# A change to a kernel

A Trainium2 kernel in raw Bass. Each change is traced through the code before it is run; then its result is given, and at the end why.

## The inputs

From the reference program:

~~~python
kernel_name = 'mk_vit_tower_postln_d1_tok_img768_r4_71e3e2'
~~~

The reference program's inputs, by name, type and shape:

~~~text
x: float32 [16, 3, 96, 96]
L0_tok_Wp: float32 [192, 768]
L0_tok_bp: float32 [192]
L0_attn_w_qkv: float32 [192, 2304]
L0_attn_w_out: float32 [768, 192]
L0_attn_b_out: float32 [192]
L0_ffn_Wqk: float32 [192, 384]
L0_ffn_bqk: float32 [384]
L0_ffn_Wv: float32 [3, 192, 64]
L0_ffn_bv: float32 [3, 64]
L0_ffn_conv_w: float32 [64, 1, 3]
L0_ffn_conv_b: float32 [64]
L0_ffn_glob: float32 [4, 64]
L0_ffn_pos_bias: float32 [64, 64]
L0_ffn_Wg1: float32 [192, 32]
L0_ffn_bg1: float32 [32]
L0_ffn_Wg2: float32 [32, 3]
L0_ffn_bg2: float32 [3]
L0_ffn_Wp: float32 [192, 192]
L0_ffn_bp: float32 [192]
~~~

## The kernel

This version passes the check below. Parts that the changes do not touch are left out, as marked.

~~~python
from contextlib import ExitStack
import concourse.bass as bass
from concourse import mybir
F32 = mybir.dt.float32
F32R = mybir.dt.float32r
BF16 = mybir.dt.bfloat16
ALU = mybir.AluOpType
ACT = mybir.ActivationFunctionType
AX = mybir.AxisListType
IMAGES, TOK, SLOT = 16, 36, 64
GROUPS, GI = 2, 8
GT = GI * TOK
DIM, NCH = 192, 2
DUP = 256
PATCH, PK = 768, 6
PAIRS, HD = 6, 64
SCALE = 0.125
WINDOW_SIDE = 32
NEG = -1.0e30
C_IDENT, C_CAUSAL, C_OUTSIDE, C_EPS, C_MEAN = 0, 128, 164, 165, 166
C_END = C_MEAN + 128
B_TOK, B_OUT, B_FFN, B_QK, B_CONVW, B_CONVB, B_G1 = 0, 2, 4, 6, 10, 13, 14
B_END = 15
F_GATE = 512
F_VAL = F_GATE + 128
F_PROJ = F_VAL + DIM
F_END = F_PROJ + DUP
X_PIECES = [slice(0, 1), slice(1, 2), slice(2, 4), slice(4, 6)]
X_LATER = [slice(0, 3), slice(3, 6)]
QK_PIECES = [slice(0, 1), slice(1, 2), slice(2, 4), slice(4, 6)]
WARM_UP = 20
TILE_IMAGES = [(0, 3), (3, 6), (6, 8)]
TILES = len(TILE_IMAGES)
ROWS = 3 * TOK
FV_TILES = [(0, 1), (2,)]
KEYS = TOK + 1
QK_RING = 3
ENTRIES = ([("attn", g, p) for g in range(GROUPS) for p in range(PAIRS)]
           + [("ffn", g, p) for g in range(GROUPS) for p in range(2)])
ENTRY_OF = {e: n for n, e in enumerate(ENTRIES)}
PE_ORDER = """
em 0, em 1, em 2, em 3, em 4, em 5, em 6, qk 0, em 7, em 8, em 9, qk 1, s 0, v 0 0, s 1, em 10, em 11
v 0 1, t 0, qk 2, v 0 2, s 2, t 1, qk 3, rows 0, s 3, pv 0, qk 4, v 1 0, t 2, qk 5, pv 1, s 4, v 1 1, pv 2
s 5, v 1 2, t 3, qk 6, pv 3, t 4, qk 7, s 6, t 5, pv 4, s 7, qk 8, pv 5, outa 0 0, outb 0 0, t 6, s 8
outa 0 1, outb 0 1, outa 0 2, outb 0 2, pv 6, qk 9, t 7, tr 0, s 9, qk 10, t 8, pv 7, s 10, gate 0, t 9
qk 11, fv 0 0, s 11, t 10, pv 8, pv 9, fv 0 1, lg 0, pv 10, t 11, outa 1 0, pv 11, outa 1 1, outb 1 0
outb 1 1, outa 1 2, outb 1 2, qk 12, tr 1, s 12, qk 13, gate 1, s 13, t 12, qk 14, lg 1, pv 12, t 13
fv 1 0, qk 15, pv 13, s 14, s 15, fv 1 1, res2 0 0, one2 0 0, out2 0 0, res2 0 1, one2 0 1, out2 0 1, t 14
res2 0 2, one2 0 2, out2 0 2, pv 14, t 15, tr2 0, res2 1 0, pv 15, res2 1 1, one2 1 0, one2 1 1, out2 1 0
out2 1 1, res2 1 2, one2 1 2, out2 1 2, tr2 1
"""
ACT_ORDER = """
xs 0, xs 1, xs 2, xs 3, xs 4, xs 5, wq 0, xs 6, xs 7, xs 8, hh 0, wq 1, xs 9, xs 10, cq 0, wv 0, cq 1
xs 11, wq 2, ex 0, ex 1, cv 0 0, wq 3, wq 4, cv 0 1, cq 2, sp 0, cv 0 2, hh 1, wq 5, sp 1, cq 3, ex 2
br 0, cq 4, oh 0, cv 1 0, wo 0, ex 3, oh 1, cq 5, sp 2, oh 2, ex 4, cv 1 1, cv 1 2, sp 3, cq 6, ex 5, sp 4
oh 3, cq 7, ex 6, oh 4, sp 5, cq 8, ex 7, oh 5, sp 6, rs 0 0, rs 0 1, wf 0, rs 0 2, ex 8, cq 9, oh 6, h1 0
sp 7, cq 10, ex 9, sp 8, cg 0, sp 9, ex 10, oh 7, cq 11, oh 8, ex 11, sp 10, oh 9, oh 10, sp 11, ge 0
oh 11, rs 1 0, rs 1 1, rs 1 2, cq 12, h1 1, ex 12, cq 13, cg 1, ex 13, sp 12, cq 14, ge 1, sp 13, oh 12
oh 13, cq 15, ex 14, ex 15, rs2 0 0, sp 14, rs2 0 1, rs2 0 2, sp 15, fin 0, oh 14, oh 15, rs2 1 0, rs2 1 1
rs2 1 2, fin 1
"""
DVE_ORDER = """
xs 0, xs 1, xs 2, xs 3, xs 4, xs 5, xs 6, hl 0, xs 7, xs 8, xs 9, wv 0, im 0, xs 10, sh 0, xs 11, sh 1
nm 0, nm 1, hl 1, sh 2, br 0, pm 0, nm 2, sh 3, ol 0, nm 3, ol 1, sh 4, sh 5, ol 2, nm 4, nm 5, sh 6, ol 3
nm 6, ol 4, sh 7, ol 5, st 0 0, nm 7, ap 0 0, st 0 1, sh 8, ap 0 1, st 0 2, ap 0 2, nm 8, h1 0, ol 6, sh 9
nm 9, sh 10, nm 10, ol 7, cf 0 0, sh 11, ol 8, nm 11, cf 0 1, ol 9, ol 10, gd 0, ol 11, st 1 0, st 1 1
ap 1 0, ap 1 1, st 1 2, ap 1 2, cn 12, h1 1, sh 12, nm 12, sh 13, nm 13, gd 1, cn 14, ol 12, ol 13, sh 14
cf 1 0, nm 14, sh 15, st2 0 0, cf 1 1, st2 0 1, nm 15, st2 0 2, ap2 0 0, ap2 0 1, ap2 0 2, ol 14, fin 0
ol 15, st2 1 0, st2 1 1, st2 1 2, ap2 1 0, ap2 1 1, ap2 1 2, fin 1
"""
def steps_of(order):
    return [(w[0], *map(int, w[1:])) for w in (t.split() for t in order.replace("\n", ",").split(",")) if w]
PE_STEPS, ACT_STEPS, DVE_STEPS = steps_of(PE_ORDER), steps_of(ACT_ORDER), steps_of(DVE_ORDER)
def vit_tower(nc, x_t, tok_w, w_qk, w_v, w_out, f_w, f_g2, f_bv, pos_bias, biases, consts, bf_consts, out_t):
    with ExitStack() as ctx:
        def sb(name, shape, dt=F32):
            return ctx.enter_context(nc.sbuf_tensor(name, shape, dt))
        def sem(name):
            return ctx.enter_context(nc.semaphore(name))
# ... lines 80 to 85 left out
        wqk_f = sb("wqk_f", [128, PAIRS, NCH, 256])
# ... lines 87 to 95 left out
        ffn_hi = sb("ffn_hi", [128, NCH, F_END], F32R)
# ... lines 97 to 116 left out
        qc_t = sb("qc_t", [HD, GI, TOK])
        v_t = [sb("v_t", [128, TILES, PATCH])[:],
               x_f[:].rearrange("p g k t -> p (g k t)")[:, 0:TILES * PATCH].rearrange("p (j d) -> p j d", d=PATCH)]
        fv_t = wv_f[:].rearrange("p c (j d) -> p (c j) d", d=DIM)
        d_t = sb("d_t", [128, 2, GI, KEYS])
        p_t = sb("p_t", [128, 2, GT])
        pt_t = sb("pt_t", [ROWS, 2, TILES, 2, 3, TOK])
        image_t = sb("image_t", [ROWS, 3])
        mx_t = sb("mx_t", [128, n_seq, GI])
        sm_t = sb("sm_t", [128, n_seq, 3, GI])
        o_hi = x_hi
        o_lo = x_lo
        y_hi, y_lo = (t[:].rearrange("p k d -> p (k d)")[:, 0:GROUPS * 2 * GT].rearrange(
            "p (g c t) -> p g c t", g=GROUPS, c=2) for t in (tw_hi, tw_lo))
        ones_f = sb("ones_f", [128, 128])
        ones_r = sb("ones_r", [128, ROWS], F32R)
        ident_r = sb("ident_r", [128, 128], F32R)
        diag = sb("diag", [128, 2, DIM])
        rows_r = sb("rows_r", [128, 2, DIM], F32R)
        ln_st = sb("ln_st", [ROWS, TILES, 6])
        ln_mv = sb("ln_mv", [ROWS, TILES, 2])
        ln_ln = sb("ln_ln", [ROWS, TILES, 1])
        ln_rs = sb("ln_rs", [ROWS, TILES, 1])
        g1_t = sb("g1_t", [33, GI, SLOT])
        conv_b = sb("conv_b", [HD, 1])
        spare = wqk_f[:].rearrange("p a c d -> p (a c d)")
        n_gm, n_gs = GROUPS * 5 * GI * 3, GROUPS * 6 * GI
        gm = spare[:, 0:n_gm].rearrange("p (g z i e) -> p g z i e", g=GROUPS, z=5, e=3)
        gs = spare[:, n_gm:n_gm + n_gs].rearrange("p (g z i) -> p g z i", g=GROUPS, z=6)
        tok_t = spare[0:ROWS, 1024:1024 + 256 * TILES].rearrange("p (t d) -> p t d", d=256)
        wgt = sb("wgt", [128, GROUPS, 2, GI])
        out_s = tw_f[:].rearrange("p k d -> p (k d)")[:, 0:GROUPS * NCH * GT].rearrange(
            "p (g c t) -> p g c t", g=GROUPS, c=NCH)
        proj = [ctx.enter_context(nc.psum_tensor(f"proj{i}", [128, 512], F32)) for i in range(3)]
        score = [ctx.enter_context(nc.psum_tensor(f"score{i}", [128, 512], F32)) for i in range(2)]
        trans = ctx.enter_context(nc.psum_tensor("trans", [128, TILES, 2, SLOT], F32))
        outp = [ctx.enter_context(nc.psum_tensor(f"outp{i}", [128, 512], F32)) for i in range(2)]
        embed_bank = [score, outp]
        ld_const, ld_wv, ld_wo, ld_ffn, ld_small = (sem(s) for s in ("ld_const", "ld_wv", "ld_wo", "ld_ffn", "ld_small"))
        ld_x = [[sem(f"ld_x{g}{n}") for n in range(len(pieces))] for g, pieces in enumerate((X_PIECES, X_LATER))]
        ld_tok = [sem(f"ld_tok{n}") for n in range(len(X_PIECES))]
        ld_qk = [sem(f"ld_qk{n}") for n in range(len(QK_PIECES))]
        ld_bias = sem("ld_bias")
        st_out, zeros_s = sem("st_out"), sem("zeros_s")
        zeroed, band_s = sem("zeroed"), sem("band_s")
        tok_hi, tok_lo, x_hi_s, x_lo_s = (sem(s) for s in ("tok_hi", "tok_lo", "x_hi_s", "x_lo_s"))
        qk_hi, qk_lo, wv_hi_s, wv_lo_s, wo_hi_s, wo_lo_s = (
            sem(s) for s in ("qk_hi", "qk_lo", "wv_hi_s", "wv_lo_s", "wo_hi_s", "wo_lo_s"))
        posmask_s, image_s, conv_b_s = sem("posmask_s"), sem("image_s"), sem("conv_b_s")
        ffn_hi_s, ffn_lo_s, h1_hi_s, h1_lo_s = (sem(s) for s in ("ffn_hi_s", "ffn_lo_s", "h1_hi_s", "h1_lo_s"))
        embedded = sem("embedded")
        h_hi_s, h_lo_s = sem("h_hi_s"), sem("h_lo_s")
        diag_s, ident_s, rows_hi_s, rows_s = (sem(s) for s in ("diag_s", "ident_s", "rows_hi_s", "rows_s"))
        projected, summed = sem("projected"), sem("summed")
        scored = sem("scored")
        transposed = sem("transposed")
        attended = sem("attended")
        q_s, k_s, taps_s = sem("q_s"), sem("k_s"), sem("taps_s")
        v_s = sem("v_s")
        shifted, exped, normed, split = (sem(s) for s in ("shifted", "exped", "normed", "split"))
        o_hi_s, o_lo_s = sem("o_hi_s"), sem("o_lo_s")
        var_s, log_s, rstd_s, tok_s = (sem(s) for s in ("var_s", "log_s", "rstd_s", "tok_s"))
        g1_s, gate_exp, gate_exp2, gated, conv_s, fv_s = (
            sem(s) for s in ("g1_s", "gate_exp", "gate_exp2", "gated", "conv_s", "fv_s"))
        gate_d, gate_g = sem("gate_d"), sem("gate_g")
        outs_a, outs_d = sem("outs_a"), sem("outs_d")
        dve_chain = sem("dve_chain")
        uses, freed_by, ready = {}, [], {}
        v_order = [w[1:] for w in ACT_STEPS if w[0] == "cv"]
        fv_order = [w[1:] for w in DVE_STEPS if w[0] == "cf"]
        norms = [(w[0][2:], w[1], w[2]) for w in DVE_STEPS if w[0] in ("ap", "ap2")]
        stats = [(w[0][2:], w[1], w[2]) for w in DVE_STEPS if w[0] in ("st", "st2")]
        turns = [(w[0][2:], w[1]) for w in PE_STEPS if w[0] in ("tr", "tr2")]
        sums = [(w[0][4:] if w[0] == "outb" else "2", w[1], w[2]) for w in PE_STEPS if w[0] in ("outb", "out2")]
        n_projected = 0
        def plan(kind, key, freed):
            nonlocal n_projected
            uses[(kind, key)] = len(freed_by)
            freed_by.append(freed)
            if kind not in ("out", "out2"):
                n_projected += 1
                ready[(kind, key)] = n_projected
        for w in PE_STEPS:
            kind, key = w[0], w[1:] if len(w) > 2 else w[1]
            if kind == "qk":
                plan("q", key, (q_s, key + 1) if ENTRIES[key][0::2] != ("ffn", 0) else (taps_s, ENTRIES[key][1] + 1))
                plan("k", key, (k_s, key + 1))
            elif kind == "v":
                for half in range(2):
                    plan("v", (*key, half), (v_s, 2 * v_order.index(key) + half + 1))
            elif kind == "outa":
                plan("out", key, (tok_s, norms.index(("", *key)) + 1))
            elif kind == "res2":
                plan("out2", key, (tok_s, norms.index(("2", *key)) + 1))
            elif kind == "tr":
                for c in range(NCH):
                    plan(kind, (key, c), (h1_lo_s, NCH * key + c + 1))
            elif kind == "tr2":
                plan(kind, (key, 0), (outs_a, key + 1))
                plan(kind, (key, 1), (outs_d, key + 1))
            elif kind == "rows":
                plan(kind, key, (rows_s, 1))
            elif kind == "gate":
                plan("g1", key, (g1_s, key + 1))
            elif kind == "fv":
                plan("fv", key, (fv_s, fv_order.index(key) + 1))
            elif kind == "lg":
                plan("lg", key, (gate_d, key + 1))
        def bank(kind, key):
            return proj[uses[(kind, key)] % 3]
        def hcols(t, g, c):
            return t[:, c, GT * g:GT * g + GT]
        def htile(h, c, g, t):
            first, last = TILE_IMAGES[t]
            return h[:, c, GT * g + TOK * first:GT * g + TOK * last]
        def by_image(ap):
            return ap.rearrange("p (i t) -> p i t", t=TOK)
        def by_key(n):
            width = KEYS if ENTRIES[n][0] == "attn" else TOK
            return score[n % 2][:, 0:GI * KEYS].rearrange("p (i t) -> p i t", t=KEYS), width
        def tile_rows(t):
            return TOK * (TILE_IMAGES[t][1] - TILE_IMAGES[t][0])
        def tile_cols(t):
            return slice(TOK * TILE_IMAGES[t][0], TOK * TILE_IMAGES[t][1])
        def piece_of(g, k):
            return [n for n, ks in enumerate((X_PIECES, X_LATER)[g]) if ks.start <= k < ks.stop][0]
        ZEROED = 8
        block = ctx.enter_context(nc.Block())
        @block.sync
        def _(sp):
            for n, ks in enumerate(X_PIECES):
                sp.dma_start(tw_f[:, ks], tok_w[:, ks]).then_inc(ld_tok[n], 16)
                sp.dma_start(x_f[:, 0, ks], x_t[:, 0, ks]).then_inc(ld_x[0][n], 16)
            sp.dma_start(bias[:], biases).then_inc(ld_bias, 16)
            sp.dma_start(wqk_f[:, QK_PIECES[0]], w_qk[:, QK_PIECES[0]]).then_inc(ld_qk[0], 16)
            sp.dma_start(x_f[:, 1, X_LATER[0]], x_t[:, 1, X_LATER[0]]).then_inc(ld_x[1][0], 16)
            sp.dma_start(wqk_f[:, QK_PIECES[1]], w_qk[:, QK_PIECES[1]]).then_inc(ld_qk[1], 16)
            sp.dma_start(x_f[:, 1, X_LATER[1]], x_t[:, 1, X_LATER[1]]).then_inc(ld_x[1][1], 16)
            sp.dma_start(bfc[:], bf_consts).then_inc(ld_const, 16)
            sp.dma_start(const[:], consts).then_inc(ld_const, 16)
            sp.dma_start(wv_f[:], w_v).then_inc(ld_wv, 16)
            for n in (2, 3):
                sp.dma_start(wqk_f[:, QK_PIECES[n]], w_qk[:, QK_PIECES[n]]).then_inc(ld_qk[n], 16)
            sp.dma_start(wo_f[:], w_out).then_inc(ld_wo, 16)
            sp.dma_start(ffn_f[:], f_w).then_inc(ld_ffn, 16)
            sp.dma_start(fg2_w[:], f_g2).then_inc(ld_small, 16)
            sp.dma_start(bv_all[:], f_bv).then_inc(ld_small, 16)
            sp.dma_start(posb[:], pos_bias).then_inc(ld_small, 16)
            for g in range(GROUPS):
                cols = slice(g * GT, (g + 1) * GT)
                sp.wait_ge(outs_a, g + 1)
                sp.dma_start(out_t[0:128, cols], out_s[:, g, 0]).then_inc(st_out, 16)
                sp.wait_ge(outs_d, g + 1)
                sp.dma_start(out_t[128:DIM, cols], out_s[0:64, g, 1]).then_inc(st_out, 16)
            sp.wait_ge(st_out, 32 * GROUPS)
        @block.gpsimd
        def _(pool):
            pool.memset(g1_t[:], 0.0).then_inc(zeroed, 1)
            pool.memset(ones_r[:].bitcast(F32), 0.0).then_inc(zeroed, 1)
            pool.memset(ones_f[:], 1.0).then_inc(zeroed, 1)
            pool.memset(k_t[:, :, :, TOK:KEYS], 0.0).then_inc(zeroed, 1)
            pool.memset(band[:], 0.0).then_inc(zeroed, 1)
            pool.wait_ge(zeroed, 5)
            pool.memset(g1_t[32:33], 1.0).then_inc(zeroed, 1)
            pool.memset(ones_r[0:1].bitcast(F32), 1.0).then_inc(zeroed, 1)
            pool.memset(ones_r[32:33].bitcast(F32), 1.0).then_inc(zeroed, 1)
            pool.wait_ge(zeroed, ZEROED)
            def lo_part(lo, hi, raw, done, before):
                nc.gpsimd.tensor_tensor(lo, raw[:, 0], hi[:, 0].bitcast(F32), ALU.subtract).then_inc(done, 1)
                pool.wait_ge(done, before + 1)
                nc.gpsimd.tensor_tensor(hi[64:128, 1], raw[64:128, 1], hi[64:128, 1].bitcast(F32),
                                        ALU.subtract).then_inc(done, 1)
                pool.wait_ge(done, before + 2)
            def pair_lo(p):
                pool.wait_ge(qk_hi, p + 1)
                lo_part(wqk_lo[:, p], wqk_hi[:, p], wqk_f[:, p], qk_lo, 2 * p)
            pair_lo(0)
            pool.wait_ge(ld_const, 32)
            nc.gpsimd.tensor_copy(band[:, 0:TOK], bfc[:, 128:128 + TOK]).then_inc(band_s, 1)
            pair_lo(1)
            pair_lo(2)
            pool.wait_ge(ld_bias, 16)
            for layer, col in enumerate((B_OUT, B_FFN)):
                for c, width in enumerate((128, 64)):
                    nc.gpsimd.tensor_tensor(diag[:, layer, 128 * c:128 * c + width], ident[:, 0:width],
                                            bias[:, col + c:col + c + 1].broadcast_to([128, width]),
                                            ALU.mult).then_inc(diag_s, 1)
            for p in range(3, PAIRS):
                pair_lo(p)
            pool.wait_ge(wo_hi_s, 1)
            nc.gpsimd.tensor_tensor(wo_lo[:], wo_f[:], wo_hi[:].bitcast(F32), ALU.subtract).then_inc(wo_lo_s, 1)
            pool.wait_ge(wo_lo_s, 1)
            pool.wait_ge(ffn_hi_s, 1)
            lo_part(ffn_lo[:], ffn_hi[:], ffn_f[:], ffn_lo_s, 0)
        @block.scalar
        def _(act):
            act.preload_act_table_set("natural_log_exp_and_others")
            def split_inputs(n):
                g, k = divmod(n, PK)
                if g == 0:
                    act.wait_ge(ld_tok[piece_of(0, k)], 16)
                    nc.scalar.activation(tw_hi[:, k], tw_f[:, k], ACT.Copy).then_inc(tok_hi, 1)
                act.wait_ge(ld_x[g][piece_of(g, k)], 16)
                nc.scalar.activation(x_hi[:, g, k], x_f[:, g, k], ACT.Copy).then_inc(x_hi_s, 1)
            def pair_weights(p):
                act.wait_ge(ld_qk[[n for n, ps in enumerate(QK_PIECES) if ps.start <= p < ps.stop][0]], 16)
                nc.scalar.activation(wqk_hi[:, p], wqk_f[:, p], ACT.Copy).then_inc(qk_hi, 1)
            def value_weights():
                act.wait_ge(ld_wv, 16)
                nc.scalar.activation(wv_hi[:], wv_f[:], ACT.Copy).then_inc(wv_hi_s, 1)
            def out_weights():
                act.wait_ge(ld_wo, 16)
                nc.scalar.activation(wo_hi[:], wo_f[:], ACT.Copy).then_inc(wo_hi_s, 1)
            def ffn_weights():
                act.wait_ge(ld_ffn, 16)
                nc.scalar.activation(ffn_hi[:], ffn_f[:], ACT.Copy).then_inc(ffn_hi_s, 1)
            def embedding_hi(g):
                act.wait_ge(ld_bias, 16)
                for m in range(NCH):
                    act.wait_ge(embedded, NCH * g + m + 1)
                    nc.scalar.activation(hcols(h_hi, g, m), embed_bank[g][m][:, 0:GT], ACT.Identity,
                                         bias=bias[:, B_TOK + m:B_TOK + m + 1]).then_inc(h_hi_s, 1)
            def copy_q_k(n):
# ... lines 340 to 347 left out
                if kind == "attn":
                    nc.scalar.activation(q_to, q, ACT.Copy).then_inc(q_s, 1)
                    act.wait_ge(projected, ready[("k", n)])
                    nc.scalar.activation(k_to, k, ACT.Copy).then_inc(k_s, 1)
                else:
                    col = B_QK + 2 * p
                    nc.scalar.activation(q_to, q, ACT.Identity, bias=bias[:, col:col + 1]).then_inc(q_s, 1)
                    if p == 0:
                        act.wait_ge(conv_b_s, 2)
                        if g:
                            act.wait_ge(scored, ENTRY_OF[("ffn", 0, 0)] + 1)
                        nc.scalar.activation(qc_t[:], by_image(q[0:HD]), ACT.Identity, bias=conv_b[:],
                                             scale=bias[0:HD, B_CONVW + 1:B_CONVW + 2]).then_inc(taps_s, 1)
                    act.wait_ge(projected, ready[("k", n)])
                    nc.scalar.activation(k_to, k, ACT.Identity, bias=bias[:, col + 1:col + 2]).then_inc(k_s, 1)
            def copy_values(g, j):
                rows = tile_rows(j)
                for half in range(2):
                    act.wait_ge(projected, ready[("v", (g, j, half))])
                    nc.scalar.activation(v_t[g][0:rows, j, 384 * half:384 * half + 384],
                                         bank("v", (g, j, half))[0:rows, 0:384], ACT.Copy).then_inc(v_s, 1)
            def exp_scores(n):
                s, width = by_key(n)
                act.wait_ge(shifted, n + 1)
                nc.scalar.activation(s[:, :, 0:width], d_t[:, n % 2, :, 0:width], ACT.Exp, scale=SCALE).then_inc(exped, 1)
            def split_transposed(n):
                act.wait_ge(transposed, n + 1)
                if n >= 2:
                    act.wait_ge(attended, n - 1)
                if n == 0:
                    act.wait_ge(image_s, 1)
                for i, tiles in enumerate((TILES, TILES, 2)):
                    nc.scalar.activation(pt_t[:, n % 2, 0:tiles, :, i], trans[0:ROWS, 0:tiles, :, 0:TOK], ACT.Copy,
                                         scale=image_t[:, i:i + 1]).then_inc(split, 1)
            def outputs_hi(n):
                kind, g, p = ENTRIES[n]
                act.wait_ge(attended, n + 1)
                dst = o_hi[:, g, p] if kind == "attn" else y_hi[:, g, p]
                nc.scalar.activation(dst, outp[n % 2][:, 0:GT], ACT.Copy).then_inc(o_hi_s, 1)
            def bias_rows(n):
                act.wait_ge(ld_const, 32)
                nc.scalar.activation(ident_r[:], ident, ACT.Copy).then_inc(ident_s, 1)
                act.wait_ge(projected, ready[("rows", n)])
                nc.scalar.activation(rows_r[:], bank("rows", n)[:, 0:2 * DIM].rearrange("p (l d) -> p l d", d=DIM),
                                     ACT.Copy).then_inc(rows_hi_s, 1)
            def inverse_deviation(layer, g, t):
                n = stats.index((layer, g, t))
                rows = tile_rows(t)
                act.wait_ge(var_s, n + 1)
                nc.scalar.activation(ln_ln[0:rows, t], ln_mv[0:rows, t, 1:2], ACT.Ln, bias=eps[0:rows]).then_inc(log_s, 1)
                act.wait_ge(log_s, n + 1)
                if n >= TILES:
                    act.wait_ge(tok_s, norms.index(stats[n - TILES]) + 1)
                nc.scalar.activation(ln_rs[0:rows, t], ln_ln[0:rows, t], ACT.Exp, scale=-0.5).then_inc(rstd_s, 1)
            def split_h1(g):
                for c in range(NCH):
                    act.wait_ge(projected, ready[("tr", (g, c))])
                    nc.scalar.activation(hcols(h_hi, g, c), bank("tr", (g, c))[:, 0:GT], ACT.Copy).then_inc(h1_hi_s, 1)
            def copy_result(g):
                act.wait_ge(projected, ready[("tr2", (g, 0))])
                nc.scalar.activation(out_s[:, g, 0], bank("tr2", (g, 0))[:, 0:GT], ACT.Copy).then_inc(outs_a, 1)
            def gate_hidden(g):
                act.wait_ge(projected, ready[("g1", g)])
                src = by_image(bank("g1", g)[0:32, 0:GT])
                act.wait_ge(zeroed, ZEROED)
                if g:
                    act.wait_ge(gate_d, g)
                nc.scalar.activation(g1_t[0:32, :, 0:TOK], src, ACT.Relu,
                                     bias=bias[0:32, B_G1:B_G1 + 1]).then_inc(g1_s, 1)
            def gate_exps(g):
                act.wait_ge(gate_d, g + 1)
                nc.scalar.activation(gm[:, g, 1], gm[:, g, 0], ACT.Exp).then_inc(gate_exp, 1)
                act.wait_ge(gate_g, g + 1)
                nc.scalar.activation(gm[:, g, 3], gm[:, g, 2], ACT.Exp).then_inc(gate_exp2, 1)
# ... lines 422 to 457 left out
        def _(dve):
            nc.vector.memset(zeros[:], 0.0).then_inc(zeros_s, 1)
            chain = [0]
            def link(ins):
                chain[0] += 1
                ins.then_inc(dve_chain, 1)
                dve.wait_ge(dve_chain, chain[0])
            def inputs_lo(n):
                g, k = divmod(n, PK)
                if g == 0:
                    dve.wait_ge(tok_hi, n + 1)
                    nc.vector.tensor_tensor(tw_lo[:, k], tw_f[:, k], tw_hi[:, k].bitcast(F32),
                                            ALU.subtract).then_inc(tok_lo, 1)
                dve.wait_ge(x_hi_s, n + 1)
                nc.vector.tensor_tensor(x_lo[:, g, k], x_f[:, g, k], x_hi[:, g, k].bitcast(F32),
                                        ALU.subtract).then_inc(x_lo_s, 1)
            def values_lo():
                dve.wait_ge(wv_hi_s, 1)
                nc.vector.tensor_tensor(wv_lo[:], wv_f[:, 0], wv_hi[:, 0].bitcast(F32),
                                        ALU.subtract).then_inc(wv_lo_s, 1)
                nc.vector.tensor_tensor(wv_hi[64:128, 1], wv_f[64:128, 1], wv_hi[64:128, 1].bitcast(F32),
                                        ALU.subtract).then_inc(wv_lo_s, 1)
            def embedding_lo(g):
                dve.wait_ge(ld_bias, 16)
                for m in range(NCH):
                    dve.wait_ge(h_hi_s, NCH * g + m + 1)
                    nc.vector.scalar_tensor_tensor(
                        out=hcols(h_lo, g, m), in0=embed_bank[g][m][:, 0:GT], scalar=bias[:, B_TOK + m:B_TOK + m + 1],
                        in1=hcols(h_hi, g, m).bitcast(F32), op0=ALU.add, op1=ALU.subtract).then_inc(h_lo_s, 1)
            def image_columns():
                dve.wait_ge(ld_const, 32)
                nc.vector.tensor_reduce(image_t[:], ident[0:ROWS, 0:ROWS].rearrange("p (i t) -> p i t", t=TOK), AX.X,
                                        ALU.add).then_inc(image_s, 1)
            def position_mask():
                dve.wait_ge(ld_small, 16 * 3)
                dve.wait_ge(ld_const, 32)
                nc.vector.scalar_tensor_tensor(out=posmask[:], in0=posb[:], scalar=1.0 / SCALE,
                                               in1=const[:, C_CAUSAL:C_CAUSAL + TOK], op0=ALU.mult,
                                               op1=ALU.add).then_inc(posmask_s, 1)
                dve.wait_ge(ld_bias, 16)
                nc.vector.tensor_tensor(conv_b[:], bias[0:HD, B_QK:B_QK + 1], bias[0:HD, B_CONVW + 1:B_CONVW + 2],
                                        ALU.mult).then_inc(conv_b_s, 1)
                dve.wait_ge(conv_b_s, 1)
                nc.vector.tensor_tensor(conv_b[:], conv_b[:], bias[0:HD, B_CONVB:B_CONVB + 1],
                                        ALU.add).then_inc(conv_b_s, 1)
            def bias_rows_lo(n):
                dve.wait_ge(rows_hi_s, 1)
                src = bank("rows", n)[32:64, 0:2 * DIM].rearrange("p (l d) -> p l d", d=DIM)
                nc.vector.tensor_tensor(rows_r[32:64], src, rows_r[32:64].bitcast(F32), ALU.subtract).then_inc(rows_s, 1)
            def shift_scores(n):
                s, width = by_key(n)
                dve.wait_ge(scored, n + 1)
                link(nc.vector.tensor_reduce(mx_t[:, n], s[:, :, 0:width], AX.X, ALU.max))
                if n >= 2:
                    dve.wait_ge(exped, n - 1)
                nc.vector.tensor_tensor(d_t[:, n % 2, :, 0:width], s[:, :, 0:width],
                                        mx_t[:, n].unsqueeze(2).broadcast_to([128, GI, width]),
                                        ALU.subtract).then_inc(shifted, 1)
            def normalise(n):
                kind, g, p = ENTRIES[n]
                e, width = by_key(n)
                dve.wait_ge(exped, n + 1)
                link(nc.vector.tensor_reduce(sm_t[:, n, 0], e[:, :, 0:TOK], AX.X, ALU.add))
                if kind == "attn":
                    link(nc.vector.scalar_tensor_tensor(out=sm_t[:, n, 1], in0=e[:, :, TOK], scalar=outside,
                                                        in1=sm_t[:, n, 0], op0=ALU.mult, op1=ALU.add))
                    link(nc.vector.reciprocal(sm_t[:, n, 2], sm_t[:, n, 1]))
                else:
                    link(nc.vector.reciprocal(sm_t[:, n, 1], sm_t[:, n, 0]))
                    dve.wait_ge(gated, 3 * g + 3)
                    link(nc.vector.tensor_tensor(sm_t[:, n, 2], sm_t[:, n, 1], wgt[:, g, p], ALU.mult))
                if n >= 2:
                    dve.wait_ge(transposed, n - 1)
                nc.vector.tensor_tensor(by_image(p_t[:, n % 2]), e[:, :, 0:TOK],
                                        sm_t[:, n, 2].unsqueeze(2).broadcast_to([128, GI, TOK]),
                                        ALU.mult).then_inc(normed, 1)
            def outputs_lo(n):
                kind, g, p = ENTRIES[n]
                dve.wait_ge(o_hi_s, n + 1)
                hi, lo = (o_hi[:, g, p], o_lo[:, g, p]) if kind == "attn" else (y_hi[:, g, p], y_lo[:, g, p])
                nc.vector.tensor_tensor(lo, outp[n % 2][:, 0:GT], hi.bitcast(F32), ALU.subtract).then_inc(o_lo_s, 1)
            def statistics(layer, g, t):
                n = stats.index((layer, g, t))
                rows = tile_rows(t)
                dve.wait_ge(summed, sums.index((layer, g, t)) + 1)
                link(nc.vector.bn_stats(ln_st[0:rows, t], bank("out" + layer, (g, t))[0:rows, 0:DIM]))
                if n >= TILES:
                    dve.wait_ge(log_s, n - TILES + 1)
                nc.vector.bn_aggr(ln_mv[0:rows, t], ln_st[0:rows, t]).then_inc(var_s, 1)
            def normalise_tokens(layer, g, t):
                rows = tile_rows(t)
                turn = turns.index((layer, g))
                dve.wait_ge(rstd_s, stats.index((layer, g, t)) + 1)
                if turn:
                    before, g0 = turns[turn - 1]
                    dve.wait_ge(projected, ready[("tr" + before, (g0, 1))])
                src = bank("out" + layer, (g, t))[0:rows, 0:DIM]
                mean, rstd = ln_mv[0:rows, t, 0:1], ln_rs[0:rows, t]
                ins = nc.vector.tensor_scalar(tok_t[0:rows, t, 0:DIM], src, mean, rstd, ALU.subtract, ALU.mult)
                if layer == "":
                    ins = nc.vector.tensor_scalar(tok_t[0:rows, t, DIM:256], src[:, 128:DIM], mean, rstd, ALU.subtract,
                                                  ALU.mult)
                ins.then_inc(tok_s, 1)
            def split_h1_lo(g):
                for c in range(NCH):
                    dve.wait_ge(h1_hi_s, NCH * g + c + 1)
                    nc.vector.tensor_tensor(hcols(h_lo, g, c), bank("tr", (g, c))[:, 0:GT],
                                            hcols(h_hi, g, c).bitcast(F32), ALU.subtract).then_inc(h1_lo_s, 1)
            def copy_result(g):
                dve.wait_ge(projected, ready[("tr2", (g, 1))])
                nc.vector.tensor_copy(out_s[0:64, g, 1], bank("tr2", (g, 1))[0:64, 0:GT]).then_inc(outs_d, 1)
            def expert_values(g, z):
                dve.wait_ge(ld_small, 16 * 3)
                dve.wait_ge(projected, ready[("fv", (g, z))])
                first, count, rows = FV_TILES[z][0], len(FV_TILES[z]), tile_rows(FV_TILES[z][0])
                src = bank("fv", (g, z))[0:rows, 0:count * DIM].rearrange("p (j d) -> p j d", d=DIM)
                nc.vector.tensor_tensor(fv_t[0:rows, TILES * g + first:TILES * g + first + count], src,
                                        bv_all[0:rows].unsqueeze(1).broadcast_to([rows, count, DIM]),
                                        ALU.add).then_inc(fv_s, 1)
            def convolve(n):
                g = ENTRIES[n][1]
                dve.wait_ge(q_s, n + 1)
                dve.wait_ge(taps_s, g + 1)
                q = by_image(q_t[0:HD, n % QK_RING])
                before, after = (bias[0:HD, B_CONVW + j:B_CONVW + j + 1] for j in (0, 2))
                link(nc.vector.scalar_tensor_tensor(out=qc_t[:, :, 1:TOK], in0=q[:, :, 0:TOK - 1], scalar=before,
                                                    in1=qc_t[:, :, 1:TOK], op0=ALU.mult, op1=ALU.add))
                nc.vector.scalar_tensor_tensor(out=qc_t[:, :, 0:TOK - 1], in0=q[:, :, 1:TOK], scalar=after,
                                               in1=qc_t[:, :, 0:TOK - 1], op0=ALU.mult, op1=ALU.add).then_inc(conv_s, 1)
            def gate(g):
                t = [gm[:, g, z] for z in range(5)]
# ... lines 589 to 617 left out
            for kind, *a in DVE_STEPS:
# ... lines 619 to 627 left out
                    position_mask()
                elif kind == "br":
                    bias_rows_lo(*a)
                elif kind == "sh":
                    shift_scores(*a)
                elif kind == "nm":
                    normalise(*a)
                elif kind == "ol":
                    outputs_lo(*a)
                elif kind in ("st", "st2"):
                    statistics(kind[2:], *a)
                elif kind in ("ap", "ap2"):
                    normalise_tokens(kind[2:], *a)
                elif kind == "h1":
                    split_h1_lo(*a)
                elif kind == "fin":
                    copy_result(*a)
                elif kind == "cf":
                    expert_values(*a)
                elif kind == "cn":
                    convolve(*a)
                elif kind == "gd":
                    gate(*a)
        @block.tensor
        def _(pe):
            def take(kind, key):
                n = uses[(kind, key)]
                if n >= 3:
                    pe.wait_ge(*freed_by[n - 3])
                return proj[n % 3]
# ... lines 658 to 662 left out
            def embed(n):
                g, k = divmod(n, PK)
                if g == 0:
                    pe.wait_ge(tok_lo, n + 1)
                pe.wait_ge(x_lo_s, n + 1)
                for m in range(NCH):
                    cols = slice(128 * m, 128 * m + 128)
                    for z, (a, b) in enumerate(((tw_hi, x_hi), (tw_hi, x_lo), (tw_lo, x_hi))):
                        ins = nc.tensor.matmul(embed_bank[g][m][:, 0:GT], a[:, k, cols], b[:, g, k],
                                               start=(k == 0 and z == 0), stop=(k == PK - 1 and z == 2))
                    if k == PK - 1:
                        ins.then_inc(embedded, 1)
            def project_qk(n):
# ... lines 676 to 693 left out
                for b, c in zip(banks, cols):
                    nc.tensor.matmul(b, w_hi[:, 0, c], hcols(h_lo, g, 0), start=False, stop=False)
                    nc.tensor.matmul(b, w_hi[:, 1, c], hcols(h_lo, g, 1), start=False, stop=True).then_inc(projected, 1)
            def token_rows(out, w_hi, w_lo, g, j):
                ops = [(w_hi[:, 0], h_hi, 0), (w_lo, h_hi, 0), (w_hi[:, 1], h_hi, 1), (w_hi[:, 0], h_lo, 0),
                       (w_hi[:, 1], h_lo, 1)]
                for n, (w, h, c) in enumerate(ops):
                    ins = nc.tensor.matmul(out, htile(h, c, g, j), w, start=(n == 0), stop=(n == len(ops) - 1))
                return ins
            def values(g, j):
                pe.wait_ge(wv_lo_s, 2)
                pe.wait_ge(h_lo_s, NCH * g + NCH)
                for half in range(2):
                    b = take("v", (g, j, half))
                    cols = slice(384 * half, 384 * half + 384)
                    token_rows(b[0:tile_rows(j), 0:384], wv_hi[:, :, cols], wv_lo[:, cols], g, j).then_inc(projected, 1)
            def expert_values(g, z):
                pe.wait_ge(h1_lo_s, NCH * g + NCH)
                pe.wait_ge(ffn_lo_s, 2)
                b = take("fv", (g, z))
                cols = slice(F_VAL, F_VAL + DIM)
                for n, j in enumerate(FV_TILES[z]):
                    ins = token_rows(b[0:tile_rows(j), DIM * n:DIM * n + DIM], ffn_hi[:, :, cols], ffn_lo[:, cols], g, j)
                ins.then_inc(projected, 1)
            def gate_hidden(g):
                pe.wait_ge(h1_lo_s, NCH * g + NCH)
                pe.wait_ge(ffn_lo_s, 2)
                b = take("g1", g)[:, 0:GT]
                c = slice(F_GATE, F_GATE + 128)
                for n, (w, h, k) in enumerate(((ffn_hi[:, 0, c], h_hi, 0), (ffn_lo[:, c], h_hi, 0),
                                               (ffn_hi[:, 1, c], h_hi, 1), (ffn_hi[:, 0, c], h_lo, 0),
                                               (ffn_hi[:, 1, c], h_lo, 1))):
                    ins = nc.tensor.matmul(b, w, hcols(h, g, k), start=(n == 0), stop=(n == 4))
                ins.then_inc(projected, 1)
            def logits(g):
                b = take("lg", g)
                pe.wait_ge(ld_small, 16 * 3)
                pe.wait_ge(g1_s, g + 1)
                for im in range(GI):
                    for h in range(2):
                        ins = nc.tensor.matmul(b[SLOT * h:SLOT * h + SLOT, 3 * im:3 * im + 3], g1_t[:, im], fg2_w[:],
                                               start=True, stop=True)
                ins.then_inc(projected, 1)
# ... lines 737 to 765 left out
            def transposes(n):
                if n >= 1:
                    pe.wait_ge(split, 3 * n)
                pe.wait_ge(normed, n + 1)
                for j in range(TILES):
                    ins = nc.tensor.transpose(trans[0:tile_rows(j), j].rearrange("p h s -> p (h s)"),
                                              p_t[:, n % 2, tile_cols(j)], ident)
                ins.then_inc(transposed, 1)
            def outputs(n):
# ... lines 775 to 779 left out
                if kind == "attn":
                    pe.wait_ge(v_s, 2 * max(v_order.index((g, j)) + 1 for j in range(TILES)))
                else:
                    pe.wait_ge(fv_s, max(fv_order.index((g, z)) + 1 for z in range(2)))
                pe.wait_ge(split, 3 * n + 3)
                val = v_t[g] if kind == "attn" else fv_t[:, TILES * g:TILES * g + TILES]
# ... lines 786 to 793 left out
            def bias_rows(n):
                b = take("rows", n)
                pe.wait_ge(diag_s, 4)
                nc.tensor.matmul(b[:, 0:2 * DIM], ones_f[:], diag[:].rearrange("p l d -> p (l d)"), start=True,
                                 stop=True).then_inc(projected, 1)
            def residual(b, g, t, layer):
                rows = tile_rows(t)
                pe.wait_ge(rows_s, 1)
                nc.tensor.matmul(b[0:rows, 0:DIM], ones_r[:, 0:rows], rows_r[:, layer], start=True, stop=False,
                                 skip_group_check=True)
                for c, width in enumerate((128, 64)):
                    for part in (h_hi, h_lo):
                        nc.tensor.matmul(b[0:rows, 128 * c:128 * c + width], htile(part, c, g, t), ident_r[:, 0:width],
                                         start=False, stop=False, skip_group_check=True)
            def add_pair(b, g, t, p):
                rows, cols, n = tile_rows(t), tile_cols(t), ENTRY_OF[("attn", g, p)]
                pe.wait_ge(o_hi_s, n + 1)
                nc.tensor.matmul(b[0:rows, 0:DIM], o_hi[:, g, p, cols], wo_hi[:, p, 0:DIM], start=False, stop=False,
                                 skip_group_check=True)
                nc.tensor.matmul(b[0:rows, 0:DIM], o_hi[:, g, p, cols], wo_lo[:, p, 0:DIM], start=False, stop=False,
                                 skip_group_check=True)
                pe.wait_ge(o_lo_s, n + 1)
                return nc.tensor.matmul(b[0:rows, 0:DIM], o_lo[:, g, p, cols], wo_hi[:, p, 0:DIM], start=False,
                                        stop=(p == PAIRS - 1), skip_group_check=True)
            def project_out(g, t):
                pe.wait_ge(wo_lo_s, 1)
                b = take("out", (g, t))
                residual(b, g, t, 0)
                for p in range(PAIRS - 1):
                    add_pair(b, g, t, p)
            def project_out_last(g, t):
                add_pair(bank("out", (g, t)), g, t, PAIRS - 1).then_inc(summed, 1)
            def expert_residual(g, t):
                residual(take("out2", (g, t)), g, t, 1)
            def project_experts(g, t, c):
                b, n = bank("out2", (g, t)), ENTRY_OF[("ffn", g, c)]
                rows, cols, w = tile_rows(t), tile_cols(t), slice(F_PROJ, F_PROJ + DIM)
                pe.wait_ge(o_hi_s, n + 1)
                nc.tensor.matmul(b[0:rows, 0:DIM], y_hi[:, g, c, cols], ffn_hi[:, c, w], start=False, stop=False,
                                 skip_group_check=True)
                if c == 0:
                    nc.tensor.matmul(b[0:rows, 0:DIM], y_hi[:, g, c, cols], ffn_lo[:, w], start=False, stop=False,
                                     skip_group_check=True)
                pe.wait_ge(o_lo_s, n + 1)
                ins = nc.tensor.matmul(b[0:rows, 0:DIM], y_lo[:, g, c, cols], ffn_hi[:, c, w], start=False,
                                       stop=(c == 1), skip_group_check=True)
                if c == 1:
                    ins.then_inc(summed, 1)
            def to_features(layer, g):
                b = [take("tr" + layer, (g, c)) for c in range(NCH)]
                for t in range(TILES):
                    rows, cols = tile_rows(t), tile_cols(t)
                    pe.wait_ge(tok_s, norms.index((layer, g, t)) + 1)
                    for c in range(NCH):
                        width = 64 if c and layer else 128
                        ins = nc.tensor.transpose(b[c][0:width, cols], tok_t[0:rows, t, 128 * c:128 * c + width],
                                                  ident[0:rows, 0:rows])
                        if t == TILES - 1:
                            ins.then_inc(projected, 1)
# ... lines 853 to 885 left out
def kernel(**inputs):
# ... lines 887 to 938 left out
    args = [nc.dram_tensor(k, a.shape, mybir.dt.from_np(a.dtype), kind="ExternalInput").ap() for k, a in arrays.items()]
    out = nc.dram_tensor("out_t", (DIM, IMAGES * TOK), F32, kind="ExternalOutput").ap()
# ... lines 941 to 944 left out
~~~

## The check

Each version is built for the chip and then run in the instruction-level simulator with its race detector on. The run must end, and the outputs must be finite and agree with the reference within bounds. A version can fail by a data race, a semaphore race, a deadlock, NaN or inf, wrong values, a read of memory that it has not written, or a refusal by the build. The simulator fills memory that was never written with NaN and refuses most reads of bytes that still belong to an earlier tile. The race detector takes semaphore waits and drains, with what follows from them, as order. Queue order serves between TensorE's matmuls and transposes, except in the row-tile case below; on another engine it does not order a compute instruction's write after an earlier compute instruction's read, whatever the distance. It also counts as data races, when nothing orders them, two engines on one PSUM bank and 32-partition quadrant, reads included; two matmuls from different row tiles of one tiling mode into one bank and quadrant; and two Pool instructions in which different Q7 cores both read or both write the same 16 partitions, the cores being counted from each operand's start partition. A wait on an engine's compute instruction covers its earlier compute instructions. Most reads of SBUF or PSUM bytes last written under another tensor's name are refused, padding included.

## Change 1, to the kernel above

~~~diff
--- before.py
+++ after.py
@@ -34,6 +34,7 @@
 ROWS = 3 * TOK
 FV_TILES = [(0, 1), (2,)]
 KEYS = TOK + 1
+TOKEN_SUM = 0
 QK_RING = 3
 ENTRIES = ([("attn", g, p) for g in range(GROUPS) for p in range(PAIRS)]
            + [("ffn", g, p) for g in range(GROUPS) for p in range(2)])
@@ -45,9 +46,9 @@
 outa 0 1, outb 0 1, outa 0 2, outb 0 2, pv 6, qk 9, t 7, tr 0, s 9, qk 10, t 8, pv 7, s 10, gate 0, t 9
 qk 11, fv 0 0, s 11, t 10, pv 8, pv 9, fv 0 1, lg 0, pv 10, t 11, outa 1 0, pv 11, outa 1 1, outb 1 0
 outb 1 1, outa 1 2, outb 1 2, qk 12, tr 1, s 12, qk 13, gate 1, s 13, t 12, qk 14, lg 1, pv 12, t 13
-fv 1 0, qk 15, pv 13, s 14, s 15, fv 1 1, res2 0 0, one2 0 0, out2 0 0, res2 0 1, one2 0 1, out2 0 1, t 14
-res2 0 2, one2 0 2, out2 0 2, pv 14, t 15, tr2 0, res2 1 0, pv 15, res2 1 1, one2 1 0, one2 1 1, out2 1 0
-out2 1 1, res2 1 2, one2 1 2, out2 1 2, tr2 1
+fv 1 0, qk 15, pv 13, s 14, s 15, fv 1 1, one2 0 0, out2 0 0, one2 0 1, out2 0 1, t 14, one2 0 2, out2 0 2
+pv 14, t 15, tr2 0, res2 1 0, pv 15, res2 1 1, one2 1 0, one2 1 1, out2 1 0, out2 1 1, res2 1 2, one2 1 2
+out2 1 2, tr2 1
 """
 ACT_ORDER = """
 xs 0, xs 1, xs 2, xs 3, xs 4, xs 5, wq 0, xs 6, xs 7, xs 8, hh 0, wq 1, xs 9, xs 10, cq 0, wv 0, cq 1
@@ -65,8 +66,8 @@
 nm 6, ol 4, sh 7, ol 5, st 0 0, nm 7, ap 0 0, st 0 1, sh 8, ap 0 1, st 0 2, ap 0 2, nm 8, h1 0, ol 6, sh 9
 nm 9, sh 10, nm 10, ol 7, cf 0 0, sh 11, ol 8, nm 11, cf 0 1, ol 9, ol 10, gd 0, ol 11, st 1 0, st 1 1
 ap 1 0, ap 1 1, st 1 2, ap 1 2, cn 12, h1 1, sh 12, nm 12, sh 13, nm 13, gd 1, cn 14, ol 12, ol 13, sh 14
-cf 1 0, nm 14, sh 15, st2 0 0, cf 1 1, st2 0 1, nm 15, st2 0 2, ap2 0 0, ap2 0 1, ap2 0 2, ol 14, fin 0
-ol 15, st2 1 0, st2 1 1, st2 1 2, ap2 1 0, ap2 1 1, ap2 1 2, fin 1
+cf 1 0, nm 14, sh 15, ad2 0 0, st2 0 0, cf 1 1, ad2 0 1, st2 0 1, nm 15, ad2 0 2, st2 0 2, ap2 0 0
+ap2 0 1, ap2 0 2, ol 14, fin 0, ol 15, st2 1 0, st2 1 1, st2 1 2, ap2 1 0, ap2 1 1, ap2 1 2, fin 1
 """
 def steps_of(order):
     return [(w[0], *map(int, w[1:])) for w in (t.split() for t in order.replace("\n", ",").split(",")) if w]
@@ -133,6 +134,8 @@
         ident_r = sb("ident_r", [128, 128], F32R)
         diag = sb("diag", [128, 2, DIM])
         rows_r = sb("rows_r", [128, 2, DIM], F32R)
+        rows_ffn = sb("rows_ffn", [ROWS, DIM])
+        tok_b = sb("tok_b", [ROWS, TILES, DIM])
         ln_st = sb("ln_st", [ROWS, TILES, 6])
         ln_mv = sb("ln_mv", [ROWS, TILES, 2])
         ln_ln = sb("ln_ln", [ROWS, TILES, 1])
@@ -175,6 +178,7 @@
         v_s = sem("v_s")
         shifted, exped, normed, split = (sem(s) for s in ("shifted", "exped", "normed", "split"))
         o_hi_s, o_lo_s = sem("o_hi_s"), sem("o_lo_s")
+        rows_ffn_s, tok_b_s, added = sem("rows_ffn_s"), sem("tok_b_s"), sem("added")
         var_s, log_s, rstd_s, tok_s = (sem(s) for s in ("var_s", "log_s", "rstd_s", "tok_s"))
         g1_s, gate_exp, gate_exp2, gated, conv_s, fv_s = (
             sem(s) for s in ("g1_s", "gate_exp", "gate_exp2", "gated", "conv_s", "fv_s"))
@@ -186,6 +190,7 @@
         fv_order = [w[1:] for w in DVE_STEPS if w[0] == "cf"]
         norms = [(w[0][2:], w[1], w[2]) for w in DVE_STEPS if w[0] in ("ap", "ap2")]
         stats = [(w[0][2:], w[1], w[2]) for w in DVE_STEPS if w[0] in ("st", "st2")]
+        adds = [w[1:] for w in DVE_STEPS if w[0] == "ad2"]
         turns = [(w[0][2:], w[1]) for w in PE_STEPS if w[0] in ("tr", "tr2")]
         sums = [(w[0][4:] if w[0] == "outb" else "2", w[1], w[2]) for w in PE_STEPS if w[0] in ("outb", "out2")]
         n_projected = 0
@@ -206,6 +211,8 @@
                     plan("v", (*key, half), (v_s, 2 * v_order.index(key) + half + 1))
             elif kind == "outa":
                 plan("out", key, (tok_s, norms.index(("", *key)) + 1))
+            elif kind == "one2" and key[0] == TOKEN_SUM:
+                plan("out2", key, (added, adds.index(key) + 1))
             elif kind == "res2":
                 plan("out2", key, (tok_s, norms.index(("2", *key)) + 1))
             elif kind == "tr":
@@ -234,6 +241,10 @@
         def by_key(n):
             width = KEYS if ENTRIES[n][0] == "attn" else TOK
             return score[n % 2][:, 0:GI * KEYS].rearrange("p (i t) -> p i t", t=KEYS), width
+        def token_sum(layer, g):
+            return layer == "2" and g == TOKEN_SUM
+        def to_norm(layer, g, t):
+            return tok_b[:, t] if token_sum(layer, g) else bank("out" + layer, (g, t))
         def tile_rows(t):
             return TOK * (TILE_IMAGES[t][1] - TILE_IMAGES[t][0])
         def tile_cols(t):
@@ -308,6 +319,12 @@
             pool.wait_ge(wo_lo_s, 1)
             pool.wait_ge(ffn_hi_s, 1)
             lo_part(ffn_lo[:], ffn_hi[:], ffn_f[:], ffn_lo_s, 0)
+            pool.wait_ge(rows_ffn_s, 1)
+            for t in range(TILES):
+                rows = tile_rows(t)
+                pool.wait_ge(tok_s, norms.index(("", TOKEN_SUM, t)) + 1)
+                nc.gpsimd.tensor_tensor(tok_b[0:rows, t], tok_t[0:rows, t, 0:DIM], rows_ffn[0:rows],
+                                        ALU.add).then_inc(tok_b_s, 1)
         @block.scalar
         def _(act):
             act.preload_act_table_set("natural_log_exp_and_others")
@@ -388,6 +405,7 @@
                 act.wait_ge(ld_const, 32)
                 nc.scalar.activation(ident_r[:], ident, ACT.Copy).then_inc(ident_s, 1)
                 act.wait_ge(projected, ready[("rows", n)])
+                nc.scalar.activation(rows_ffn[:], bank("rows", n)[0:ROWS, DIM:2 * DIM], ACT.Copy).then_inc(rows_ffn_s, 1)
                 nc.scalar.activation(rows_r[:], bank("rows", n)[:, 0:2 * DIM].rearrange("p (l d) -> p l d", d=DIM),
                                      ACT.Copy).then_inc(rows_hi_s, 1)
             def inverse_deviation(layer, g, t):
@@ -502,6 +520,7 @@
                                         ALU.add).then_inc(conv_b_s, 1)
             def bias_rows_lo(n):
                 dve.wait_ge(rows_hi_s, 1)
+                dve.wait_ge(rows_ffn_s, 1)
                 src = bank("rows", n)[32:64, 0:2 * DIM].rearrange("p (l d) -> p l d", d=DIM)
                 nc.vector.tensor_tensor(rows_r[32:64], src, rows_r[32:64].bitcast(F32), ALU.subtract).then_inc(rows_s, 1)
             def shift_scores(n):
@@ -536,11 +555,19 @@
                 dve.wait_ge(o_hi_s, n + 1)
                 hi, lo = (o_hi[:, g, p], o_lo[:, g, p]) if kind == "attn" else (y_hi[:, g, p], y_lo[:, g, p])
                 nc.vector.tensor_tensor(lo, outp[n % 2][:, 0:GT], hi.bitcast(F32), ALU.subtract).then_inc(o_lo_s, 1)
+            def add_tokens(g, t):
+                rows = tile_rows(t)
+                dve.wait_ge(summed, sums.index(("2", g, t)) + 1)
+                dve.wait_ge(tok_b_s, t + 1)
+                link(nc.vector.tensor_tensor(tok_b[0:rows, t], bank("out2", (g, t))[0:rows, 0:DIM], tok_b[0:rows, t],
+                                             ALU.add))
+                dve.sem_inc(added, 1)
             def statistics(layer, g, t):
                 n = stats.index((layer, g, t))
                 rows = tile_rows(t)
-                dve.wait_ge(summed, sums.index((layer, g, t)) + 1)
-                link(nc.vector.bn_stats(ln_st[0:rows, t], bank("out" + layer, (g, t))[0:rows, 0:DIM]))
+                if not token_sum(layer, g):
+                    dve.wait_ge(summed, sums.index((layer, g, t)) + 1)
+                link(nc.vector.bn_stats(ln_st[0:rows, t], to_norm(layer, g, t)[0:rows, 0:DIM]))
                 if n >= TILES:
                     dve.wait_ge(log_s, n - TILES + 1)
                 nc.vector.bn_aggr(ln_mv[0:rows, t], ln_st[0:rows, t]).then_inc(var_s, 1)
@@ -551,7 +578,9 @@
                 if turn:
                     before, g0 = turns[turn - 1]
                     dve.wait_ge(projected, ready[("tr" + before, (g0, 1))])
-                src = bank("out" + layer, (g, t))[0:rows, 0:DIM]
+                if layer and t == 0:
+                    dve.wait_ge(tok_b_s, TILES)
+                src = to_norm(layer, g, t)[0:rows, 0:DIM]
                 mean, rstd = ln_mv[0:rows, t, 0:1], ln_rs[0:rows, t]
                 ins = nc.vector.tensor_scalar(tok_t[0:rows, t, 0:DIM], src, mean, rstd, ALU.subtract, ALU.mult)
                 if layer == "":
@@ -634,6 +663,8 @@
                     normalise(*a)
                 elif kind == "ol":
                     outputs_lo(*a)
+                elif kind == "ad2":
+                    add_tokens(*a)
                 elif kind in ("st", "st2"):
                     statistics(kind[2:], *a)
                 elif kind in ("ap", "ap2"):
@@ -826,10 +857,11 @@
             def expert_residual(g, t):
                 residual(take("out2", (g, t)), g, t, 1)
             def project_experts(g, t, c):
-                b, n = bank("out2", (g, t)), ENTRY_OF[("ffn", g, c)]
+                first = c == 0 and g == TOKEN_SUM
+                b, n = take("out2", (g, t)) if first else bank("out2", (g, t)), ENTRY_OF[("ffn", g, c)]
                 rows, cols, w = tile_rows(t), tile_cols(t), slice(F_PROJ, F_PROJ + DIM)
                 pe.wait_ge(o_hi_s, n + 1)
-                nc.tensor.matmul(b[0:rows, 0:DIM], y_hi[:, g, c, cols], ffn_hi[:, c, w], start=False, stop=False,
+                nc.tensor.matmul(b[0:rows, 0:DIM], y_hi[:, g, c, cols], ffn_hi[:, c, w], start=first, stop=False,
                                  skip_group_check=True)
                 if c == 0:
                     nc.tensor.matmul(b[0:rows, 0:DIM], y_hi[:, g, c, cols], ffn_lo[:, w], start=False, stop=False,
~~~

### Trace

1. The diff, hunk by hunk:
- `TOKEN_SUM = 0` names group 0.
- PE_ORDER loses `res2 0 0`, `res2 0 1`, `res2 0 2`. DVE_ORDER gains `ad2 0 0..2`, each ahead of its `st2 0 t`.
- New SBUF `rows_ffn` [108, 192] and `tok_b` [108, 3, 192]; 768 + 2304 bytes per partition.
- New semaphores `rows_ffn_s`, `tok_b_s`, `added`; new list `adds`.
- `plan` books `out2` for group 0 at `one2`, freed by `added`.
- Helpers `token_sum` and `to_norm`.
- Pool tail: three adds reading `tok_t` and `rows_ffn`, writing `tok_b`.
- ACT `bias_rows` copies a second region of the rows bank into `rows_ffn`; DVE `bias_rows_lo` waits on it.
- DVE `add_tokens`; `statistics` and `normalise_tokens` read through `to_norm`; a `tok_b_s` wait for layer "2" at t = 0; dispatch of `ad2`.
- PE `project_experts` takes the bank and starts the group itself for g = 0, c = 0.

2. Does the bank booking stay consistent? `one2 0 0` has three words, so its key is (0, 0), and `adds.index((0, 0))` is 0. The sequence near it is fv 1 0, q 15, k 15, fv 1 1, out2 (0,0), (0,1), (0,2), tr2 (0,0), tr2 (0,1), out2 (1,0). `take` for (0,0) waits on q 15, `(q_s, 16)`; (0,1) waits on k 15; (0,2) waits on fv 1 1, `(fv_s, 4)`, met by `cf 1 1`, which stands before `ad2 0 1`. Then tr2 (0,0) waits `added` 1, tr2 (0,1) waits `added` 2, and out2 (1,0) waits `added` 3. Each has its `ad2` ahead of the DVE steps that need the result. No cycle appears here, subject to the omitted dispatch lines, which are unchanged.

3. The accumulation flags. With the residual gone, the first matmul has `start=first`, that is True for g = 0, c = 0, over `b[0:rows, 0:DIM]`. The ffn_lo, y_lo and c = 1 matmuls follow with start False over the same columns, so the group clears and then accumulates. For g = 1, `first` is False and `res2 1 t` still starts the group.

4. Are the values the same? The rows bank is `ones_f` against `diag`, so every partition holds both bias rows; columns DIM:2*DIM are the B_FFN row. `rows_ffn` takes partitions 0 to 107 of it. `tok_t[.., 0:DIM]` is the normalised token that `tr 0` turns into h_hi + h_lo, so token plus bias matches the dropped residual. Layer 0's duplicate columns 192:256 are not read. The sum is numerically sound if those bytes are intact when read.

5. The rows bank order. ACT reads it twice; DVE waits `rows_hi_s` 1 and `rows_ffn_s` 1 before its own read, so the two engines do not meet on the bank. The bank is freed through `rows_s`, after DVE. That closes the bank conflict question.

6. Operand rules. The Pool add has SBUF operands only. `add_tokens` has one PSUM input, `bank("out2", ...)`, and one SBUF input, which the Trainium skill's PSUM page permits VectorE. All start at partition 0, so the quadrants agree. The Pool adds give each Q7 core the same partitions on every operand.

7. `tok_b` itself. Pool writes tile t and increments `tok_b_s`; `add_tokens` waits `tok_b_s` t + 1, then updates in place. The `link` waits for completion before `dve.sem_inc(added, 1)`, so `added` does not run ahead of the PSUM read. `bn_stats` follows that same chain wait, so dropping its `summed` wait is covered: `add_tokens` did it for the same tile.

8. Space: the growth is 3072 bytes; the total cannot be formed because several allocations are left out. Semaphores grow by three.

9. Now the moved read: `tok_t`. It is one buffer with three tile slots, shared by every group and layer. Its writers in DVE order are `ap 0 0..2`, `ap 1 0..2`, `ap2 0 0..2`, `ap2 1 0..2`. Formerly its only printed reader was `to_features` on PE, and each reuse was guarded by `dve.wait_ge(projected, ready[("tr" + before, (g0, 1))])`. Pool is now a second reader:
`pool.wait_ge(tok_s, norms.index(("", TOKEN_SUM, t)) + 1)`, giving values 1, 2, 3. That orders the read after the write for group 0. Is the next write ordered after the read?

10. First reuse, `ap 1 0`: layer is "", g = 1, t = 0. It waits `rstd_s` 4, then `turn` is 1, so it waits for `projected` of tr (0,1). The added guard is `if layer and t == 0: dve.wait_ge(tok_b_s, TILES)`; layer "" is falsy, so it is skipped. The instruction then writes `tok_t[0:108, 0, 0:DIM]`, the bytes that Pool's t = 0 add reads. `ap 1 1` and `ap 1 2` do likewise for tiles 1 and 2, the last with 72 rows.

11. Could another path carry Pool's completion to DVE by then? `tok_b_s` is new, so only the diff's lines can wait on it: `add_tokens` and the layer "2" guard. Both come later in DVE_ORDER, with `ad2 0 0` standing after `ap 1 2`. Pool's three adds are the last instructions of its block, and they increment nothing but `tok_b_s`. Pool's earlier signals, `ffn_lo_s` 2 among them, are issued before the adds and say nothing of them. The omitted `gate` lines cannot wait on a semaphore the diff introduces outside them, and `gate_g` is not incremented anywhere in the Pool block. PE's `tr 0` proves only PE's own read.

12. So the read of `tok_t` tile 0 on Pool and the write by `ap 1 0` on DVE have no order either way: `tok_s` 1 precedes the read, but nothing ties the read before the later write. In time Pool may well finish early, as `ap 1 0` comes after all of group 1's projections. The skill's overview says engines run in parallel and synchronise only through semaphores, so that distance gives no order, and the detector counts waits.

13. The next reuse, `ap2 0 0`, does wait `tok_b_s` 3, and `ap2 0 1` and `ap2 0 2` follow it on the same queue behind that wait. This guard is sound but stands one reuse too late.

14. Weighing: bank booking, flags, values, operand legality and the rows bank hold in the printed lines. The write-after-read conflict on `tok_t` between Pool and DVE lacks an ordering wait on every schedule and is met at `ap 1 0`, before any `ad2`. Wrong values would need Pool to be very late, so they rank below it. A data race is forecast.

Verdict before the run: it fails with a data race (chance of passing: 4 in 100).

### Result

The version failed with a data race.

~~~text
RaceCondition: Single-core race (core 0)
WRITE(wqk_f) without proper synchronization with prior op READ(wqk_f) which is Pool instruction #34, but this WRITE is only synchronized with Pool instructions through #33.
Prior Instruction I-143 :  PL TensorTensor wait:S[tok_s]>=1 out=[dt.float32@tok_b_set:[[576, 108], [1, 192]]] in=[dt.float32@wqk_f_set+1024:[[3072, 108], [1, 192]], dt.float32@rows_ffn_set:[[192, 108], [1, 192]]] op=AluOpType.add  update:S[tok_b_s]++1
Current Instruction I-881 : DVE TensorScalarPtr wait:S[projected]>=35 out=[dt.float32@wqk_f_set+1024:[[3072, 108], [1, 192]]] in=[dt.float32@proj1_set:[[512, 108], [1, 192]], dt.float32@ln_mv_set:[[6, 108], [1, 1]], dt.float32@ln_rs_set:[[3, 108], [1, 1]]] op0=AluOpType.subtract reverse0=False op1=AluOpType.mult reverse1=False apply_transpose=False is_tensor_scalar_addr=False is_scalar_tensor_tensor=False is_tensor_tensor_scan=False negate_second_output=False 
~~~

## Trying a fix

Steps 10 to 12 found this fault. I-143, Pool's read of `tok_t` tile 0 inside `wqk_f` at +1024, precedes I-881, the `ap 1 0` write. That write waits only for `projected` 35, and its Pool knowledge ends at #33. The `tok_b_s` guard must cover the first reuse.

~~~diff
--- before.py
+++ after.py
@@ -579,5 +579,5 @@
                     before, g0 = turns[turn - 1]
                     dve.wait_ge(projected, ready[("tr" + before, (g0, 1))])
-                if layer and t == 0:
+                if turn and t == 0:
                     dve.wait_ge(tok_b_s, TILES)
                 src = to_norm(layer, g, t)[0:rows, 0:DIM]
~~~

`turn` is 1 for `ap 1 0`, so DVE now waits for all three Pool adds before it overwrites any tile; later reuses follow that wait. The adds need only `rows_ffn_s` 1, `ffn_hi_s` 1 and `tok_s` up to 3, all signalled earlier, so no cycle forms. The count of three is never exceeded. What remains is a second fault hidden behind this race, perhaps around `added` or in left-out lines; the printed ones show none. Chance of passing: 88 in 100.

The patched version passed the check.

The pass confirms that moving the guard to the first reuse closes the race; no second fault showed. The patch is a cure and keeps the whole change. At `ap 1 0` it waits for all three adds, where tile 0's alone would do; a wait for t + 1 at each tile is finer. The forecast's "need only" is false: Pool's earlier waits, such as `wo_hi_s` 1, stand before the adds too. The patched version was not run on a chip.

## Why change 1 failed

The rule is that an earlier read and a later write of the same bytes on different engines need a semaphore order; the Trainium skill's architecture overview has engines synchronise only through semaphores. Before the change PE's transposes were the printed reader of `tok_t`, and the `projected` wait covered them. A chip is exposed too: a late Pool add would take group 1's tokens. How often is not run.

The trace in hindsight. Steps 9 to 12 decided it: the second reader, the falsy layer `""` and no other path from Pool. One side remark is false. Step 12: "`ap 1 0` comes after all of group 1's projections". By then DVE has waited for `summed` only up to 5, from `outb 1 1`; `outa 1 2` and `outb 1 2` come later in PE_ORDER, as do `gate 1` and `fv 1 0`. The finding does not rest on it. The patched version keeps the bank booking, accumulation flags, `added` and step 8's space growth, and its pass settles those doubts for the simulator. The left-out `gate` lines in step 11 did not matter.

To carry over. When a change gives a reused buffer a reader on another engine, find the very next write to those bytes in the writer's order and check that this write, not only a later reuse, is ordered after the new read, by a wait on the new reader's semaphore or by a chain of waits that starts from that read's completion.
